# A change to a kernel

A Trainium2 kernel in raw Bass. Each change is traced through the code before it is run; then its result is given, and at the end why.

## The inputs

From the reference program:

~~~python
kernel_name = 'mk_cond_seq_d4_seqx_r4_bf9d7d'
~~~

The reference program's inputs, by name, type and shape:

~~~text
x: float32 [4, 512, 288]
cond_1152: float32 [4, 288]
L0_cond_w_adaln: float32 [288, 1728]
L0_cond_b_adaln: float32 [1728]
L0_cond_w_qkv: float32 [288, 864]
L0_cond_b_qkv: float32 [864]
L0_cond_w_proj: float32 [288, 288]
L0_cond_b_proj: float32 [288]
L0_cond_w_gate: float32 [288, 4]
L0_cond_w1: float32 [4, 288, 1152]
L0_cond_b1: float32 [4, 1152]
L0_cond_w2: float32 [4, 1152, 288]
L0_cond_b2: float32 [4, 288]
L1_cond_qkv_w: float32 [288, 864]
L1_cond_qkv_b: float32 [864]
L1_cond_out_w: float32 [288, 288]
L1_cond_out_b: float32 [288]
L1_cond_w1: float32 [288, 1152]
L1_cond_b1: float32 [1152]
L1_cond_w2: float32 [1152, 288]
L1_cond_b2: float32 [288]
L1_cond_ada_w: float32 [288, 1728]
L1_cond_ada_b: float32 [1728]
L2_cond_W_qkv: float32 [288, 864]
L2_cond_b_qkv: float32 [864]
L2_cond_W_proj: float32 [288, 288]
L2_cond_b_proj: float32 [288]
L2_cond_W_fc1: float32 [288, 1152]
L2_cond_b_fc1: float32 [1152]
L2_cond_W_fc2: float32 [1152, 288]
L2_cond_b_fc2: float32 [288]
L2_cond_W_ada: float32 [288, 1728]
L2_cond_b_ada: float32 [1728]
L3_cond_P: float32 [288, 64]
L3_cond_W: float32 [2016, 288]
L3_cond_b: float32 [2016]
~~~

## The kernel

This version passes the check below. Parts that the changes do not touch are left out, as marked.

~~~python
import concourse.bass as bass
from concourse import mybir
from contextlib import ExitStack
F32 = mybir.dt.float32
F32R = mybir.dt.float32r
BF16 = mybir.dt.bfloat16
I32 = mybir.dt.int32
ALU = mybir.AluOpType
ACT = mybir.ActivationFunctionType
AX = mybir.AxisListType
ADD = bass.bass_isa.ReduceOp.add
B, N, C = 4, 512, 288
TOK = B * N
HEADS, HD = 16, 18
HID = 4 * C
EXPERTS = 4
LAYERS = 3
P = 128
TT = N // P
NT = TOK // P
KC = C // P
TAIL = C - KC * P
T3 = 3 * TAIL
TB = T3 + 2
HG = HEADS // 4
QKC = 2 * C
QN = (QKC + P - 1) // P
HM = HID // P
STK = 6 * HD
MODW = 3 * C // 2
# ... lines 31 to 33 left out
UNITS = B * HM
# ... lines 35 to 41 left out
SQUARINGS = 16
RSQRT_SEED = float(0x5F3759DF - (1 << 30) - (1 << 22))
# ... lines 44 to 55 stand in the diff
FIRST = len(TAIL_STEPS) - O_STEPS
def build(nc, x, cond, layers, l3_P, l3_W, l3_b, out):
    ctx = ExitStack()
    with ctx:
        BASE = (nc.sbuf_base + 31) // 32 * 32
        top = [BASE]
        def at(name, shape, dt, offset):
            return nc.alloc_sbuf_tensor_at(name, shape, dt, offset=offset)
# ... lines 64 to 73 left out
        XR = new("residual", [P, NT, C], F32)
        xo = region(2 * KC * TOK * 4)
        XS = at("x_split", [P, B, 2, KC, N], F32R, xo)
        OT = at("o_t", [P, B * HG, N], F32, xo)
        XT = new("x_tail", [TB, TOK], F32R)
        ra = region(32768)
# ... lines 80 to 82 left out
        OH_ = at("o_hi", [P, KC, N], F32R, ra + 5632)
        FX = at("x_mod", [P, KC + 1, N], F32, ra + 16384)
        OL = at("o_lo", [P, KC, N], F32R, ra + 22528)
        OX = at("o_tail", [TB, N], F32R, ra + 26624)
        QR = at("qk_r", [P, 2, N], F32, ra + 28672)
# ... lines 88 to 102 left out
        GG = at("u_rot", [P, KC + 1, B * D3], F32, UT0 + 4352)
        rb = region(59392)
# ... lines 105 to 114 stand in the diff
        W2H = at("w2_hi", [P, HM, C], F32R, rb + 23040)
        W2L = at("w2_lo", [P, HM, C], F32R, rb + 33408)
        TA = at("attn_branch", [P, 2, C], F32, rb + 56064)
        HH = at("hid_hi", [P, 3, N], F32R, rb + 43776)
# ... lines 119 to 125 stand in the diff
        RAWP = RAWB[:, 0:3 * C].rearrange("p (k n) -> p k n", k=3)
        RAW2 = RAWB[:, :].rearrange("p (k n) -> p k n", k=HM)
        WPH = new("wproj_hi", [P, KC, C], F32R)
        WPL = new("wproj_lo", [P, KC, C], F32R)
        WPT = new("wproj_tail", [TB, C], F32R)
        GMSA = new("gate_msa", [P, B, C], F32)
# ... lines 132 to 138 stand in the diff
        RST = new("rstd", [P, NT], F32)
        RSH = new("minus_half_var", [P, TT], F32)
# ... lines 141 to 145 left out
        SC = new("silu_c", [97, 3, B], F32)
# ... lines 147 to 158 left out
        QX = new("qr_rows", [D3, 2, C], F32)
# ... lines 160 to 172 left out
        psum = ctx.enter_context(nc.psum_tensor("psum", [P, 8, 512], F32))
        def bk(i):
            return psum[:, i, :]
        QKD = [nc.dram_tensor(f"qk_parts_d{l}", [3, B, QKC, N], BF16, kind="Internal").ap() for l in range(LAYERS)]
        ONED = nc.dram_tensor("ones_d", [HG, 16, P], BF16, kind="Internal").ap()
        GD = [nc.dram_tensor(f"mods_d{l}", [6, B, C], F32, kind="Internal").ap() for l in range(LAYERS)]
        VD = nc.dram_tensor("skew_d", [B, SKEW], F32, kind="Internal").ap()
        SCD = nc.dram_tensor("silu_d", [B, C], F32, kind="Internal").ap()
        def sem(name):
            return ctx.enter_context(nc.semaphore(name))
        s_x = [sem(f"x_loaded{b}") for b in range(B)]
        s_in = sem("cond_loaded")
        s_ra = sem("raw_a_loaded")
        s_rb = sem("raw_b_loaded")
        s_wg = sem("wgate_loaded")
        s_cst = sem("constants_made")
# ... lines 189 to 195 stand in the diff
        s_gd = sem("gate_rows_stored")
        s_gm = sem("gate_msa_loaded")
        s_gl = sem("gate_mlp_loaded")
        s_mc_ = sem("mod_cols_made")
        s_wsp = sem("weight_hi_made")
# ... lines 201 to 204 left out
        s_fx = sem("x_modulated")
# ... lines 206 to 208 left out
        s_p1 = sem("qk_part0")
        s_r1 = sem("qk_rest")
        s_p2 = sem("qk_part1")
        s_p3 = sem("qk_part2")
        s_pd = [sem(f"qk_parts_stored{i}") for i in range(PARTS)]
        s_vm = sem("v_products")
        s_v = sem("v_copied")
        s_one = sem("ones_stored")
        s_or = sem("ones_row_loaded")
# ... lines 218 to 232 left out
        s_xr = sem("ffn_added")
# ... lines 234 to 243 left out
        s_ev = sem("ffn_copied")
# ... lines 245 to 263 left out
        s_fin = sem("last_added")
        s_out = sem("stored")
# ... lines 266 to 277 stand in the diff
            return 6 if u < UNITS - HM else 2
        def steps_beside(j):
# ... lines 280 to 293 left out
        def sets_of(l):
            return [f for f, (a, _) in enumerate(SETS) if a == l]
        def steps_of(l):
            return UNITS * len(sets_of(l))
        def split_pieces(l, j):
            f, u = first_set(l) + j // UNITS, j % UNITS
            pieces, more = [], f != sets_of(l)[-1]
            if more and u >= UNITS - HM:
                pieces.append(("1", f + 1, u - (UNITS - HM)))
            if more and u >= UNITS - HM + 3:
                pieces.append(("2", f + 1, u - (UNITS - HM + 3)))
            if f != first_set(l) and u < 3:
                pieces.append(("2", f, HM - 3 + u))
# ... lines 307 to 318 stand in the diff
        def loads(order):
            total, res = 0, {}
# ... lines 321 to 334 left out
        RA, RB = loads(order_a), loads(order_b)
        def split_terms(H, L, T, XHi, XLo, XTa, wc, xc, tail):
            terms = []
            for c in range(KC):
                terms += [(H[:, c, wc], XHi[:, c, xc]), (L[:, c, wc], XHi[:, c, xc]), (H[:, c, wc], XLo[:, c, xc])]
            return terms + [(T[0:tail, wc], XTa[0:tail, xc])]
        def ada(l):
            return [ADA0, ADA[1]] if l == 0 else ADA
        def gate_rows(g):
            return (slice(0, B), 4, slice(192 * g, 192 * g + C))
        QKV_CHUNKS = [(RAWQ[:, c, :], WQH[:, c, :]) for c in range(KC)] + [(RAWQ[0:TB, KC, :], WQT[:, :])]
        def qkv_cols(w, i, by_channel):
            cols = w[:, C * i:C * (i + 1)]
            if i == 2:
                return cols
            if by_channel:
                return cols.rearrange("p (g d h) -> p g d h", g=HG, h=4)
            return cols.rearrange("p (g h d) -> p g d h", g=HG, d=HD)
        block = ctx.enter_context(nc.Block())
        @block.sync
        def _(sp):
# ... lines 356 to 373 left out
            def load_w1(f):
                w1, b1, _, _ = ffn_weights(f)
                load_k288(RAW1, w1, b1, s_ra)
            def load_w2(f):
                _, _, w2, b2 = ffn_weights(f)
                sp.dma_start(RAW2, w2.rearrange("(k p) n -> p k n", p=P)).then_inc(s_rb, 16)
# ... lines 380 to 389 stand in the diff
                        dst = MODC[:, l, :, 2 * h:2 * h + 2, :].rearrange("p c v b -> p c (v b)")
                        for c in range(KC):
                            sp.dma_start(dst[:, c, :], src[:, :, P * c:P * c + P].rearrange("v b p -> p (v b)")).then_inc(s_ml, 16)
# ... lines 393 to 399 stand in the diff
                    sp.dma_start(SC[0:96, k, :], cond[:, 96 * k:96 * k + 96].rearrange("b p -> p b")).then_inc(s_in, 16)
            load_ada(0, 0)
            for b in range(B):
                sp.dma_start(XR[:, TT * b:TT * b + TT, :], x_v[b]).then_inc(s_x[b], 16)
                if b == 1:
                    sp.wait_ge(s_ra, RA["a", 0])
                    load_k288(RAWQ, layers[0]["qkv_w"], layers[0]["qkv_b"], s_ra)
# ... lines 407 to 416 left out
            with nc.allow_non_contiguous_dma("columns of the condition"):
                for k in range(3):
                    sp.dma_start(SCD[:, 96 * k:96 * k + 96].rearrange("b p -> p b"), SC[0:96, k, :]).then_inc(s_scd, 16)
            for l in range(LAYERS):
# ... lines 421 to 423 left out
                def load_stacks(bb, g):
                    for j, q, count in PART_RUNS:
                        place = slice(HD * j, HD * (j + count))
                        rows = [QKD[l][:, bass.ds(bb, 1), C * w + 4 * HD * g:C * w + 4 * HD * (g + 1), :].rearrange("a o (d h) t -> a (o d) (h t)", h=4) for w in range(2)]
                        sp.dma_start(Q6[place, g, :, :].rearrange("p h t -> p (h t)"), rows[0][q:q + 1].to_broadcast([count, HD, 4 * N]).rearrange("a d n -> d a n")).then_inc(s_ld[g], 16)
                        sp.dma_start(K6[place, g, :, :].rearrange("p h t -> p (h t)"), rows[1][0:count].rearrange("a d n -> d a n")).then_inc(s_ld[g], 16)
                def parts_stored(b):
                    for i in range(PARTS):
                        sp.wait_ge(s_pd[i], 16 * parts_in(l, b, i))
                ones = ONED.rearrange("g a p -> g (a p)").rearrange("(o g) (h n) -> o g h n", o=1, h=4)
                for b in range(B):
                    for m in range(QN):
# ... lines 436 to 454 stand in the diff
                        store_gates(0)
                def place_max(bb, g):
# ... lines 457 to 468 left out
                def ffn_loads():
                    if l + 1 < LAYERS:
                        store_gates(l + 1)
                        sp.wait_ge(s_mod, l + 2)
                    else:
                        sp.wait_ge(s_wl, split_no["p", l] + 1)
                    load_w1(f0)
# ... lines 476 to 482 stand in the diff
                        if not (last and g == 3):
                            place_max(bb + (g + 1) // 4, (g + 1) % 4)
                        if not (last and g >= 1) and not (g == 0 and beside):
                            sp.wait_ge(s_st, 256 * l + 16 * (4 * bb + g) + 1)
                            load_stacks(bb + (g + 3) // 4, (g + 3) % 4)
                        if g == 0 and beside:
                            beside()
# ... lines 490 to 495 left out
                for f in sets_of(l):
# ... lines 497 to 503 left out
                    if not last:
                        if f >= 1:
                            sp.wait_ge(s_ev, 16 * f)
# ... lines 507 to 509 left out
                    if f == f0 and l + 1 < LAYERS:
                        sp.wait_ge(s_xa, NT * (l + 1))
                        load_gate(l + 1, 0)
                    if f == V_SET - 1:
                        sp.wait_ge(s_lo, tn(0, 2, B - 1) + 1)
# ... lines 515 to 525 left out
                                sp.dma_start(UO[i:i + 1, :, i + 1:D3], VD[:, o:o + D3 - 1 - i].unsqueeze(0)).then_inc(s_uo, 16)
# ... lines 527 to 535 stand in the diff
                sp.dma_start(out_v[b], XR[:, TT * b:TT * b + TT, :]).then_inc(s_out, 16)
            sp.wait_ge(s_out, 16 * B)
        @block.gpsimd
        def _(gp):
# ... lines 540 to 560 left out
            def reflector(k):
                n, col = C - k, slice(k, k + 1)
                rows, pivot = QX[:, 0, k:C], QX[:, 1, 0:n]
# ... lines 564 to 615 left out
        def _(act):
            def mod_row(g):
                if g == 0:
                    act.wait_ge(s_m0, 2)
# ... lines 620 to 636 stand in the diff
                    act.activation(H[:, :, :], raw, ACT.Copy).then_inc(s_wsp, 1)
                else:
                    act.activation(H[:, :, :], raw[:, 0:KC, :], ACT.Copy)
                    act.activation(T[0:TB, :], raw[0:TB, KC, :], ACT.Copy).then_inc(s_wsp, 1)
            def split_hi_tile(kind, f, m):
                if kind == "1":
                    if m == 0:
                        act.wait_ge(s_ra, RA["1", f])
                    cols = slice(P * m, P * m + P)
                    act.activation(W1H[:, :, cols], RAW1[:, 0:KC, cols], ACT.Copy)
                    act.activation(W1T[0:TB, cols], RAW1[0:TB, KC, cols], ACT.Copy).then_inc(s_wsp, 1)
                else:
                    if m == 0:
                        act.wait_ge(s_rb, RB["2", f])
                    if m < HM - 1:
                        act.wait_ge(s_h2, (HM - 1) * (B * f - 1) + m + 1)
                    else:
                        act.wait_ge(s_f2, NT * f)
                    act.activation(W2H[:, m, :], RAW2[:, m, :], ACT.Copy).then_inc(s_wsp, 1)
            def turned(l, s, b, chunks=range(KC + 1)):
                n = tn(l, s, b)
                for c in chunks:
                    rows = P if c < KC else T3
                    act.wait_ge(s_tr, 3 * n + c + 1)
                    if n >= 1:
                        act.wait_ge(s_lo, n)
                    src = psum[0:rows, CHUNK_BANK[c], :]
                    if s == 1:
                        act.activation(FX[0:rows, c, :], src, ACT.Copy).then_inc(s_fx, 1)
                    else:
                        act.activation(FX[0:rows, c, :], src, ACT.Identity,
                                       bias=MODC[0:rows, l, c, s, b:b + 1], scale=MODC[0:rows, l, c, s + 1, b:b + 1]).then_inc(s_fx, 1)
                    act.wait_ge(s_fx, 3 * n + c + 1)
                    if s == 1:
                        if b >= 1:
                            act.wait_ge(s_pj, NT * l + TT * b)
                        dst = OH_[:, c, :] if c < KC else OX[0:T3, :]
                    else:
                        dst = XS[:, b, 0, c, :] if c < KC else XT[0:T3, N * b:N * b + N]
                    act.activation(dst, FX[0:rows, c, :], ACT.Copy).then_inc(s_hi, 1)
# ... lines 677 to 692 stand in the diff
                    qk_part1(i)
                    values(l, b, (0, 1))
                values(l, b, (2, 3))
            def values(l, b, tiles):
                for t in tiles:
                    i = NT * l + TT * b + t
                    act.wait_ge(s_vm, i + 1)
                    act.activation(V[:, TT * b + t, :], psum[:, 5 + i % 2, 0:C], ACT.Copy).then_inc(s_v, 1)
            def o_t(l, i):
                act.wait_ge(s_av, 64 * l + 4 * i + 4)
                act.activation(OT[:, bass.ds(i, 1), :].rearrange("p o n -> p (o n)"), bk(6), ACT.Copy).then_inc(s_ot, 1)
            def attention(l, bb, g, first=False):
                i = 4 * bb + g
                for v in range(16):
# ... lines 707 to 709 left out
                    if v == 8 and first:
                        for k in range(PARTS):
                            act.wait_ge(s_pd[k], 16 * parts_in(l, B - 1, k))
# ... lines 713 to 715 left out
            act.wait_ge(s_in, 48)
# ... lines 717 to 723 stand in the diff
                    mod_row(0)
                    qk_parts(l, 0)
                    turned(l, 0, 2)
                    mod_row(1)
                    qk_parts(l, 1)
                    turned(l, 0, 3)
                    act.wait_ge(s_wg, 64)
                    act.activation(WGH[:, :, :], WGR[:, 0:KC, :], ACT.Copy)
# ... lines 732 to 741 stand in the diff
                    mod_rows(l + 1)
# ... lines 743 to 748 left out
                f0, J = first_set(l), steps_of(l)
                act.wait_ge(s_ra, RA["1", f0])
# ... lines 751 to 753 left out
                for j in range(FIRST, J):
# ... lines 755 to 761 left out
                    if j == FIRST:
                        act.activation(W1T[0:TB, :], RAW1[0:TB, KC, :], ACT.Copy).then_inc(s_wsp, 1)
                    for b, k in steps_beside(j):
                        if k in (2, 8):
                            turned(l, 1 if k == 2 else 2, b, (0, 1))
                        if k in (3, 9):
                            turned(l, 1 if k == 3 else 2, b, (2,))
                    if j == -1:
                        act.activation(SCT[:, 0, :], SCT[:, 1, :], ACT.Gelu_apprx_tanh)
                        split_hi("2", f0, RAW2, W2H, None, s_rb, RB["2", f0])
                    for piece in split_pieces(l, j) if j >= 0 else ():
                        split_hi_tile(*piece)
                    if l == 0 and 0 <= j < UNITS and j % HM == 7:
# ... lines 775 to 780 stand in the diff
                        for b, first in enumerate(NEXT_UNIT):
                            if u == first + 2:
                                if b == 0:
                                    act.wait_ge(s_mc_, l + 3)
                                turned(l + 1, 0, b, (0, 1))
                            if u == first + 3:
                                turned(l + 1, 0, b, (2,))
            def last_x(b):
                for c in range(KC + 1):
                    rows = P if c < KC else TAIL
# ... lines 791 to 793 left out
                    act.activation(FX[0:rows, c, :], psum[0:rows, c, :], ACT.Copy).then_inc(s_zf, 1)
            last_x(0)
            for b in range(B):
# ... lines 797 to 799 left out
                act.activation(ZT[:, :], psum[0:D3, 3, :], ACT.Copy).then_inc(s_zc, 1)
# ... lines 801 to 803 left out
        def _(pe):
            def products(dst, terms, stop=True):
                for n, (a, r) in enumerate(terms):
                    i = pe.matmul(dst, a, r, start=(n == 0), stop=(n == len(terms) - 1))
                return i
# ... lines 809 to 812 left out
            def mod(n):
                if n == 0:
                    pe.wait_ge(s_ra, RA["a", 0])
                if n == MOD_HALF:
                    pe.wait_ge(s_rb, RB["a", 0])
                    pe.wait_ge(s_gr, 1)
                    pe.wait_ge(s_pt, 1)
                if n < 4 * (KC + 1):
                    v, c = divmod(n, KC + 1)
                    vec = (0, 1, 3, 4)[v]
                    rows = P if c < KC else TAIL
# ... lines 824 to 830 left out
                for k in range(3):
                    K = 97 if k == 0 else 96
                    w, c_ = ada(0)[vec // 3][0:K, k, cols], SC[0:K, k, :]
                    lhs, rhs = (w, c_) if n < 4 * (KC + 1) else (c_, w)
                    i = pe.matmul(psum[place], lhs, rhs, start=(k == 0), stop=(k == 2))
                if n in (MOD_HALF - 1, FIRST_MODS[-1]):
# ... lines 837 to 860 stand in the diff
                    rows = P if c < KC else T3
                    if c == 0:
                        pe.wait_ge(s_xn, n + 1)
                        if n >= 1:
                            pe.wait_ge(s_fx, 3 * n)
                    if c == 1 and l == 0 and s == 2 and b >= 1:
                        pe.wait_ge(s_lc, b)
                    if c == 2:
                        pe.wait_ge(s_fx, 3 * n + 1)
                    for t in range(TT):
                        i = pe.transpose(psum[0:rows, CHUNK_BANK[c], P * t:P * t + P], XN[n % 2][:, t, P * c:P * c + rows], IDN[:, :])
                    i.then_inc(s_tr, 1)
            def qkv(l, b, beside=None):
                pe.wait_ge(s_lo, tn(l, 0, b) + 1)
                for m in range(QN):
                    i = QN * (B * l + b) + m
                    if b == 0 and m == 0:
                        pe.wait_ge(s_wl, split_no["q", l, KC] + 1)
                    if b == 0 and m == KC:
                        pe.wait_ge(s_wl, split_no["q", l, 2 * KC + 1] + 1)
# ... lines 881 to 894 stand in the diff
                        pe.wait_ge(s_v, i - 1)
                    terms = split_terms(WQH, WQL, WQT, XS[:, b, 0], XS[:, b, 1], XT[:, N * b:N * b + N],
# ... lines 897 to 904 stand in the diff
                need = 128 * l + u
                if need > 0:
                    pe.wait_ge(s_mx, need)
                for j in range(2):
                    qt = 2 * (u % 2) + j
                    mm = pe.matmul(psum[:, 2 + j, :], Q6[0:STK, 0, u // 2, P * qt:P * qt + P], K6[0:STK, 0, u // 2, :], start=True, stop=True)
                mm.then_inc(s_s, 1)
# ... lines 912 to 1047 left out
            def u_step(n):
# ... lines 1049 to 1071 left out
                else:
                    for c in range(KC + 1):
                        rows = P if c < KC else TAIL
# ... lines 1075 to 1082 left out
            def turn_last(b):
                pe.wait_ge(s_xr, NT * (len(SETS) - 1) + TT * (b + 1))
                if b == 0:
                    pe.wait_ge(s_g, UNITS * len(SETS))
                    pe.wait_ge(s_pv, EXPM_STEPS + U_STEPS)
                for c in range(KC + 1):
                    rows = P if c < KC else TAIL
# ... lines 1090 to 1094 left out
            def change_last(b):
                pe.wait_ge(s_zc, b + 1)
                for t in range(TT):
                    if b == 0:
                        pe.wait_ge(s_ev, NT * len(SETS))
# ... lines 1100 to 1106 left out
            for l in range(LAYERS):
                if l == 0:
# ... lines 1109 to 1112 left out
                    turn(l, 0, 2)
                    for n in LAST_MODS:
                        mod(n)
                    qkv(l, 1)
                    turn(l, 0, 3)
# ... lines 1118 to 1131 stand in the diff
                attention(l, 0, 0, first=True)
                with pe.Fori(0, B - 1) as bb:
# ... lines 1134 to 1139 left out
                f0, J = first_set(l), steps_of(l)
# ... lines 1141 to 1164 left out
            for b in range(B):
                pe.wait_ge(s_zf, 3 * b + 3)
                for c in range(KC + 1):
                    rows = P if c < KC else TAIL
# ... lines 1169 to 1174 left out
        def _(dve):
# ... lines 1176 to 1180 left out
            def mods(vecs):
                early = 0 in vecs
# ... lines 1183 to 1195 left out
            def split_lo_qkv(l, w):
                for n, (raw, H) in enumerate(QKV_CHUNKS):
                    dve.wait_ge(s_wsp, split_no["q", l, (KC + 1) * w + n] + 1)
                    if n < KC:
                        L, rows = WQL[:, n, :], slice(0, P)
                    else:
                        L, rows = WQT[:, :], slice(2 * TAIL, T3 + 1)
                    dve.tensor_tensor(qkv_cols(L[rows], w, True), qkv_cols(raw[rows], w, False),
                                      qkv_cols(H[rows], w, True).bitcast(F32), ALU.subtract).then_inc(s_wl, 1)
# ... lines 1205 to 1212 left out
            def stats(b, l, s, tiles=range(TT)):
                for t in tiles:
                    i = dve.bn_stats(BN6[:, t, :], XR[:, TT * b + t, :])
                link(i)
                for t in tiles:
                    i = dve.bn_aggr(MV[:, TT * b + t, :], BN6[:, t, :])
                if tiles[-1] == TT - 1:
                    link(i)
                    rsqrt(slice(TT * b, TT * b + TT))
# ... lines 1222 to 1228 left out
            def normalise(l, s, b):
                n = tn(l, s, b)
                if s == 2 and b == 0:
                    dve.wait_ge(s_st, 256 * (l + 1))
                if n >= 2:
                    dve.wait_ge(s_tr, 3 * (n - 1))
                for t in range(TT):
                    i = dve.tensor_scalar(XN[n % 2][:, t, 0:C], XR[:, TT * b + t, :], MV[:, TT * b + t, 0:1], RST[:, TT * b + t:TT * b + t + 1],
                                          ALU.subtract, ALU.mult)
                link(i)
                tails(n)
# ... lines 1240 to 1243 left out
            def low(l, s, b):
                n = tn(l, s, b)
                dve.wait_ge(s_hi, 3 * n + 2)
                if s == 1:
                    H, L, T, cols = OH_[:, :, :], OL[:, :, :], OX, slice(0, N)
                    if b == 0:
                        dve.memset(OX[T3:TB, :].bitcast(F32), 1.0)
                    if b >= 1:
                        dve.wait_ge(s_pj, NT * l + TT * b)
                else:
                    H, L, T, cols = XS[:, b, 0], XS[:, b, 1], XT, slice(N * b, N * b + N)
                dve.tensor_tensor(L, FX[:, 0:KC, :], H.bitcast(F32), ALU.subtract)
                dve.wait_ge(s_hi, 3 * n + 3)
                dve.tensor_tensor(T[TAIL:2 * TAIL, cols], FX[TAIL:2 * TAIL, KC, :], T[TAIL:2 * TAIL, cols].bitcast(F32), ALU.subtract).then_inc(s_lo, 1)
# ... lines 1258 to 1282 stand in the diff
                dve.wait_ge(s_s, 128 * l + 8 * i + u + 1)
                o = 2 * (u % 2) if bank is None else bank
                dve.tensor_reduce(MX[:, g % 2, 2 * u:2 * u + 2], psum[:, o:o + 2, :], AX.X, ALU.max, negate=True).then_inc(s_mx, 1)
# ... lines 1286 to 1301 left out
            def o_rows(l, b, tiles):
# ... lines 1303 to 1315 left out
                if tiles[-1] == TT - 1:
                    dve.wait_ge(s_on, NT * l + TT * b + TT)
                    tails(n)
            def turned_o(l, chunks):
                n = tn(l, 1, 0)
                for c in chunks:
                    rows = P if c < KC else T3
# ... lines 1323 to 1329 left out
            def attn_add(l, b, tiles):
# ... lines 1331 to 1337 left out
                rows = XR[:, TT * b + tiles[0]:TT * b + tiles[-1] + 1, :]
# ... lines 1339 to 1358 left out
            def gate_ranks(b):
# ... lines 1360 to 1372 left out
                dve.tensor_tensor(lg, lg, cmp.unsqueeze(2).to_broadcast([P, TT, EXPERTS]), ALU.subtract).then_inc(s_cw, 1)
# ... lines 1374 to 1380 left out
            def split_lo_tile(kind, f, m):
                dve.wait_ge(s_wsp, split_done(kind, f, m))
                if kind == "2":
                    dve.tensor_tensor(W2L[:, m, :], RAW2[:, m, :], W2H[:, m, :].bitcast(F32), ALU.subtract).then_inc(s_wl, 1)
# ... lines 1385 to 1387 left out
                dve.tensor_tensor(W1T[2 * TAIL:T3 + 1, cols], RAW1[2 * TAIL:T3 + 1, KC, cols], W1T[2 * TAIL:T3 + 1, cols].bitcast(F32), ALU.subtract).then_inc(s_wl, 1)
            def hidden_parts(f, u):
# ... lines 1390 to 1401 left out
                dve.tensor_tensor(HL[:, m % 3, :], HF[:, i % 2, :], HH[:, m % 3, :].bitcast(F32), ALU.subtract).then_inc(s_h, 1)
            def ffn_take(f, b):
                grp = B * f + b
                l = SETS[f][0]
# ... lines 1406 to 1412 stand in the diff
            def ffn_add(f, b):
                l, e = SETS[f]
                if b == 0 and e == 0:
                    dve.wait_ge(s_gl, 16 * (l + 1))
                dve.wait_ge(s_ev, TT * (B * f + b + 1))
                for t in range(TT):
                    w = CW[:, TT * b + t, e:e + 1] if l == 0 else 1.0
                    i = dve.scalar_tensor_tensor(T1[:, t, :], T1[:, t, :], w, GMLP[:, b, :], ALU.mult, ALU.mult)
                link(i)
                dve.tensor_tensor(XR[:, TT * b:TT * b + TT, :], XR[:, TT * b:TT * b + TT, :], T1[:, :, :], ALU.add).then_inc(s_xr, TT)
                dve.wait_ge(s_xr, NT * f + TT * (b + 1))
                if f == sets_of(l)[-1] and l + 1 < LAYERS and b < B - 1:
                    stats(b, l + 1, 0)
# ... lines 1426 to 1511 left out
            dve.memset(XT[T3:TB, :].bitcast(F32), 1.0).then_inc(s_cst, 1)
# ... lines 1513 to 1525 left out
            for l in range(LAYERS):
                if l == 0:
                    split_lo_qkv(l, 0)
                    low(l, 0, 0)
                    split_lo_qkv(l, 1)
# ... lines 1531 to 1537 stand in the diff
                    low(l, 0, 2)
                    mods((2, 3))
                    normalise(l, 0, 3)
                    qkv(l, 1)
                    low(l, 0, 3)
                    dve.wait_ge(s_ce, 1)
                    dve.tensor_tensor(WGL[:, :, :], WGR[:, 0:KC, :], WGH[:, :, :].bitcast(F32), ALU.subtract)
                    dve.tensor_tensor(WGT[2 * TAIL:T3, :], WGR[2 * TAIL:T3, KC, :], WGT[2 * TAIL:T3, :].bitcast(F32), ALU.subtract).then_inc(s_wl2, 1)
# ... lines 1546 to 1558 stand in the diff
                dve.wait_ge(s_v, NT * (l + 1))
                stage(l, 0, 0)
                for u in range(8):
                    row_max(l, 0, 1, u)
# ... lines 1563 to 1565 left out
                f0, J = first_set(l), steps_of(l)
                for j in range(FIRST, J):
# ... lines 1568 to 1588 left out
                    if j == HM // 2 and l + 1 < LAYERS:
                        mod_cols(l + 1)
                    if l == 0 and 0 <= j < UNITS and j % HM == 5:
# ... lines 1592 to 1597 stand in the diff
                        for b, first in enumerate(NEXT_UNIT):
                            if u == first:
                                normalise(l + 1, 0, b)
                            if u == first + 3:
                                low(l + 1, 0, b)
# ... lines 1603 to 1641 left out
~~~

## The check

Each version is built for the chip and then run in the instruction-level simulator with its race detector on. The run must end, and the outputs must be finite and agree with the reference within bounds. A version can fail by a data race, a semaphore race, a deadlock, NaN or inf, wrong values, a read of memory that it has not written, or a refusal by the build. The simulator fills memory that was never written with NaN and refuses most reads of bytes that still belong to an earlier tile.

## Change 1, to the kernel above

~~~diff
--- before.py
+++ after.py
@@ -44,12 +44,12 @@
 RSQRT_STEPS = 3
 TINY = 1e-37
 CHUNK_BANK = (2, 3, 2)
-QK_BANK = (0, 1, 7)
 V_SET, EXPM_SET, U_SET = 1, 2, 5
 EXPM_UNIT, U_UNIT = 15, UNITS - HM
 PARTS = 5
 O_STEPS = 11
 NEXT_UNIT = (25, 27, 32)
+QKV_UNIT = (30, 32, 33)
 TAIL_STEPS = {(2, 2): 0, (2, 5): 1, (3, 0): 2, (3, 2): 3, (3, 4): 4, (3, 6): 5}
 P_UNIT = 31
 W1_UNIT = 8 - O_STEPS
@@ -105,10 +105,10 @@
         PE_ = at("probs", [P, TT, 4, N], F32, rb)
         VST = at("v_stage", [P, HG, TT, 4, 32], F32, rb + 32768)
         V = at("v", [P, NT, C], F32, rb + 40960)
-        WQH = at("wqkv_hi", [P, KC, 3 * C], F32R, rb)
-        WQL = at("wqkv_lo", [P, KC, 3 * C], F32R, rb + 6912)
-        WQT = at("wqkv_tail", [TB, 3 * C], F32R, rb + 13824)
-        PT = at("qk_parts", [P, PARTS, 3, N], BF16, rb + 17408)
+        WQH = at("wqkv_hi", [P, KC, HID], F32R, rb)
+        WQL = at("wqkv_lo", [P, KC, HID], F32R, rb + 9216)
+        WQT = at("wqkv_tail", [TB, HID], F32R, rb + 18432)
+        PT = [at("qk_parts", [P, 3, 3, N], BF16, rb + 23040), at("qk_parts_more", [P, 2, 3, N], BF16, ra + 22528)]
         W1H = at("w1_hi", [P, KC, HID], F32R, rb)
         W1L = at("w1_lo", [P, KC, HID], F32R, rb + 9216)
         W1T = at("w1_tail", [TB, HID], F32R, rb + 18432)
@@ -119,7 +119,7 @@
         HL = at("hid_lo", [P, 3, N], F32R, rb + 49920)
         RAWA = new("raw_a", [P, 3 * HID], F32)
         RAWB = new("raw_b", [P, HM * C], F32)
-        ADA0 = at("ada0", [P, 3, 3 * C], F32, rb + 17408)
+        ADA0 = at("ada0", [P, 3, 3 * C], F32, rb + 23040)
         ADA = [RAWA[:, 0:9 * C].rearrange("p (k n) -> p k n", k=3), RAWB[:, :].rearrange("p (k n) -> p k n", k=3)]
         RAWQ = RAWA[:, 0:9 * C].rearrange("p (k n) -> p k n", k=3)
         RAW1 = RAWA[:, :].rearrange("p (k n) -> p k n", k=3)
@@ -132,7 +132,8 @@
         GMLP = new("gate_mlp", [P, B, C], F32)
         B2B = new("b2_rows", [P, 2, C], F32)
         T1 = new("branch", [P, TT, C], F32)
-        GROW = at("mod_rows", [B, 6, C], F32, top[0] - TT * C * 4 - 2 * C * 4)
+        GROW = at("mod_rows", [P, MODW], F32, top[0] - TT * C * 4)
+        GATES = at("gate_rows", [B, 2, C], F32, top[0] - TT * C * 4 + MODW * 4)
         MODC = new("mod_cols", [P, LAYERS, KC + 1, 4, B], F32)
         MV = new("ln_stats", [P, NT, 2], F32)
         BN6 = new("bn6", [P, TT, 6], F32)
@@ -189,7 +190,6 @@
         s_sce = sem("exp_of_minus_c")
         s_sc = sem("silu_made")
         s_m0 = sem("first_mod_products")
-        s_mp = sem("mod_row_products")
         s_ml = sem("mod_cols_loaded")
         s_mod = sem("mod_products")
         s_gr = sem("gate_rows_copied")
@@ -266,12 +266,22 @@
         LOAD = 16 * 2 * len(PART_RUNS)
         def tn(l, s, b):
             return 12 * l + (b if s == 0 else 3 + s + 2 * b)
-        def qk_bank(b, m):
-            return QK_BANK[(QN * b + m) % 3]
+        def qk_bank(l, b, m):
+            return (0, 1, 3 if l >= 1 and b == 0 else 7)[(QN * b + m) % 3]
         def chunk(m):
             return min(P, QKC - P * m)
+        def part_slot(i):
+            b, m = i // QN % B, i % QN
+            return m % 3 if b == B - 1 else m
+        def part(i):
+            k = part_slot(i)
+            return PT[k // 3][0:chunk(i % QN), k % 3]
+        def parts_before(i, k):
+            return sum(part_slot(n) == k for n in range(i))
         def parts_in(l, b, k):
-            return (QN * (B * l + b + 1) - k + PARTS - 1) // PARTS
+            return parts_before(QN * (B * l + b + 1), k)
+        def mods_stored(l):
+            return 16 * (1 + 8 * l)
         def rows_copied(l):
             return 2 + 4 * l
         def add_unit(u):
@@ -307,12 +317,14 @@
             return pieces
         events = []
         for l in range(LAYERS):
-            events += [("q", l, i) for i in range(3 * (KC + 1))] + ([("p", l)] if l == 0 else [])
+            if l == 0:
+                events += [("q", l, i) for i in range(3 * (KC + 1))] + [("p", l)]
             events += [("1", first_set(l)), ("2", first_set(l))]
             for j in range(steps_of(l)):
                 events += split_pieces(l, j)
             if l + 1 < LAYERS:
-                events.append(("p", l + 1))
+                events += [("q", l + 1, i) for i in range(KC + 1)] + [("p", l + 1)]
+                events += [("q", l + 1, i) for i in range(KC + 1, 3 * (KC + 1))]
         split_no = {k: i for i, k in enumerate(events)}
         def split_done(kind, f, m):
             return split_no[(kind, f, m) if (kind, f, m) in split_no else (kind, f)] + 1
@@ -380,10 +392,15 @@
                 sp.dma_start(B2B[:, f % 2, :], b2.partition_broadcast(P)).then_inc(s_b2[f % 2], 16)
             def store_gates(l):
                 sp.wait_ge(s_gr, rows_copied(l))
-                vecs = slice(2, 6, 3) if l == 0 else slice(0, 6)
-                sp.dma_start(GD[l][vecs].rearrange("v b c -> b v c"), GROW[:, vecs, :]).then_inc(s_gd, 16)
+                if l == 0:
+                    sp.dma_start(GD[l][2:6:3].rearrange("v b c -> b v c"), GATES[:, :, :]).then_inc(s_gd, 16)
+                    return
+                for n in range(4):
+                    v, a = divmod(MODW * n, C)
+                    sp.dma_start(GD[l][v, :, a:C], GROW[32 * n:32 * n + B, 0:C - a]).then_inc(s_gd, 16)
+                    sp.dma_start(GD[l][v + 1, :, 0:MODW - C + a], GROW[32 * n:32 * n + B, C - a:MODW]).then_inc(s_gd, 16)
             def load_mods(l):
-                sp.wait_ge(s_gd, 16 * (l + 1))
+                sp.wait_ge(s_gd, mods_stored(l))
                 with nc.allow_non_contiguous_dma("columns of the modulation"):
                     for h in range(2):
                         src = GD[l][3 * h:3 * h + 2]
@@ -393,7 +410,7 @@
                         for r in range(3):
                             sp.dma_start(dst[r * TAIL:(r + 1) * TAIL, KC, :], src[:, :, KC * P:C].rearrange("v b p -> p (v b)")).then_inc(s_ml, 16)
             def load_gate(l, g):
-                sp.wait_ge(s_gd, 16 * (l + 1))
+                sp.wait_ge(s_gd, mods_stored(l))
                 sp.dma_start((GMSA, GMLP)[g][:, :, :], GD[l][2 + 3 * g].partition_broadcast(P)).then_inc((s_gm, s_gl)[g], 16)
             with nc.allow_non_contiguous_dma("columns of the condition"):
                 for k in range(3):
@@ -436,19 +453,24 @@
                         i = QN * (B * l + b) + m
                         sp.wait_ge(s_p3, i + 1)
                         sp.dma_start(QKD[l][:, b, P * m:P * m + chunk(m), :].rearrange("a p t -> p a t"),
-                                     PT[0:chunk(m), i % PARTS, :, :]).then_inc(s_pd[i % PARTS], 16)
-                        if (b, m) == (2, 2):
+                                     part(i)).then_inc(s_pd[part_slot(i)], 16)
+                        if (b, m) == (2, 0):
                             sp.wait_ge(s_one, 16)
                             sp.wait_ge(s_tr, 3 * tn(l, 1, 0))
                             sp.wait_ge(s_lo, tn(l, 1, 0))
                             parts_stored(0)
                             load_stacks(0, 0)
                             sp.dma_start(K6[STK:STK + 1, 0:3, :, :], ones[:, 0:3]).then_inc(s_or, 16)
+                        if (b, m) == (3, 0):
+                            parts_stored(2)
                         if (b, m) in ((3, 0), (3, 2)):
                             load_stacks(0, 1 + m // 2)
                     if l == 0 and b == 2:
                         sp.wait_ge(s_wl, split_no["p", 0] + 1)
                         load_ada(1, 1)
+                    if l >= 1 and b == 0:
+                        sp.wait_ge(s_xr, NT * (sets_of(l - 1)[-1] + 1))
+                        load_gate(l, 1)
                     if l == 0 and b == 0:
                         sp.wait_ge(s_mod, 1)
                         load_k288(RAWP, layers[0]["out_w"], layers[0]["out_b"], s_rb)
@@ -476,7 +498,7 @@
                     if f0 >= 2:
                         sp.wait_ge(s_ev, 16 * (f0 - 1))
                     if l + 1 < LAYERS:
-                        sp.wait_ge(s_gd, 16 * (l + 2))
+                        sp.wait_ge(s_gd, mods_stored(l + 1))
                     load_w2(f0)
                 def attention_loads(bb, last, beside=None):
                     for g in range(HG):
@@ -527,9 +549,6 @@
                 if l + 2 < LAYERS:
                     sp.wait_ge(s_wl, split_no["p", l + 1] + 1)
                     load_ada(l + 2, 1)
-                if l + 1 < LAYERS:
-                    sp.wait_ge(s_xr, NT * (sets_of(l)[-1] + 1))
-                    load_gate(l + 1, 1)
             out_v = out.rearrange("b (t p) c -> b p t c", p=P)
             for b in range(B):
                 sp.wait_ge(s_fin, TT * (b + 1))
@@ -620,17 +639,17 @@
                 else:
                     act.wait_ge(s_mod, 1)
                     act.wait_ge(s_mc_, 2)
-                act.activation(GROW[:, 2 + 3 * g, :], psum[gate_rows(g)], ACT.Copy).then_inc(s_gr, 1)
+                act.activation(GATES[:, g, :], psum[gate_rows(g)], ACT.Copy).then_inc(s_gr, 1)
             def mod_rows(l):
-                rows = GROW[:, :, :].rearrange("b v c -> b (v c)")
+                act.wait_ge(s_mod, l + 1)
                 for n in range(4):
-                    act.wait_ge(s_mp, 4 * (l - 1) + n + 1)
-                    act.activation(rows[:, MODW * n:MODW * n + MODW], psum[0:B, 4 + n, 0:MODW], ACT.Copy).then_inc(s_gr, 1)
-            def split_hi_qkv(l):
-                act.wait_ge(s_ra, RA["q", l])
-                for w in range(3):
-                    for raw, H in QKV_CHUNKS:
-                        act.activation(qkv_cols(H, w, True), qkv_cols(raw, w, False), ACT.Copy).then_inc(s_wsp, 1)
+                    rows = slice(32 * n, 32 * n + B)
+                    act.activation(GROW[rows, :], psum[rows, 4, 0:MODW], ACT.Copy).then_inc(s_gr, 1)
+            def split_hi_qkv(l, w):
+                if w == 0:
+                    act.wait_ge(s_ra, RA["q", l])
+                for raw, H in QKV_CHUNKS:
+                    act.activation(qkv_cols(H, w, True), qkv_cols(raw, w, False), ACT.Copy).then_inc(s_wsp, 1)
             def split_hi(kind, n, raw, H, T, s, value):
                 act.wait_ge(s, value)
                 if T is None:
@@ -677,16 +696,19 @@
             def qk_part1(i):
                 act.wait_ge(s_r1, i + 1)
                 r = slice(0, chunk(i % QN))
-                act.activation(PT[r, i % PARTS, 1, :], QR[r, i % 2, :], ACT.Copy).then_inc(s_p2, 1)
+                act.activation(part(i)[:, 1, :], QR[r, i % 2, :], ACT.Copy).then_inc(s_p2, 1)
             def qk_parts(l, b):
                 for m in range(QN):
                     i = QN * (B * l + b) + m
+                    if l >= 1 and b == 2 and m <= KC:
+                        turned(l, 0, 3, (m,))
                     if m == QN - 1 and b < B - 1:
                         values(l, b, (0, 1))
                     act.wait_ge(s_qk, i + 1)
-                    if i >= PARTS:
-                        act.wait_ge(s_pd[i % PARTS], 16 * (i // PARTS))
-                    act.activation(PT[0:chunk(m), i % PARTS, 0, :], psum[0:chunk(m), qk_bank(b, m), :], ACT.Copy).then_inc(s_p1, 1)
+                    k = part_slot(i)
+                    if parts_before(i, k) >= 1:
+                        act.wait_ge(s_pd[k], 16 * parts_before(i, k))
+                    act.activation(part(i)[:, 0, :], psum[0:chunk(m), qk_bank(l, b, m), :], ACT.Copy).then_inc(s_p1, 1)
                     if b >= 1 or m >= 1:
                         qk_part1(i - 1)
                 if b == B - 1:
@@ -717,7 +739,8 @@
             act.activation(SCT[:, 0, :], SC[0:96, :, :].rearrange("p k b -> p (k b)"), ACT.Exp, scale=-1.0).then_inc(s_sce, 1)
             for l in range(LAYERS):
                 if l == 0:
-                    split_hi_qkv(l)
+                    for w in range(3):
+                        split_hi_qkv(l, w)
                     act.wait_ge(s_mc_, 1)
                     turned(l, 0, 0)
                     turned(l, 0, 1)
@@ -732,10 +755,8 @@
                     act.activation(WGT[:, :], WGR[0:T3, KC, :], ACT.Copy).then_inc(s_ce, 1)
                     split_hi("p", l, RAWP, WPH, WPT, s_rb, RB["p", l])
                 else:
-                    split_hi_qkv(l)
                     qk_parts(l, 0)
                     qk_parts(l, 1)
-                    turned(l, 0, 3)
                 qk_parts(l, 2)
                 qk_parts(l, 3)
                 if l + 1 < LAYERS:
@@ -775,6 +796,8 @@
                         act.wait_ge(s_cw, j // HM + 1)
                         tiles = slice(TT * (j // HM), TT * (j // HM + 1))
                         act.activation(CW[:, tiles, :], LG[:, tiles, :], ACT.Exp).then_inc(s_ce, 1)
+                    if l + 1 < LAYERS and j >= J - UNITS and u in QKV_UNIT:
+                        split_hi_qkv(l + 1, QKV_UNIT.index(u))
                     if l + 1 < LAYERS and j == J - UNITS + P_UNIT:
                         split_hi("p", l + 1, RAWP, WPH, WPT, s_rb, RB["p", l + 1])
                     if l + 1 < LAYERS and j >= J - UNITS:
@@ -837,24 +860,18 @@
                     i.then_inc(s_m0, 1)
                 if n == MOD_PRODUCTS - 1:
                     i.then_inc(s_mod, 1)
-            def mod_rows(l, u):
-                if u == 0:
-                    pe.wait_ge(s_v, NT * l)
-                    pe.wait_ge(s_ra, RA["a", l])
-                    pe.wait_ge(s_rb, RB["a", l])
-                    if l == 1:
-                        pe.wait_ge(s_gr, 2)
-                        pe.wait_ge(s_mc_, 2)
-                for j in range(12 * u // 8, 12 * (u + 1) // 8):
-                    n, k = divmod(j, 3)
+            def mod_rows(l):
+                pe.wait_ge(s_ra, RA["a", l])
+                pe.wait_ge(s_rb, RB["a", l])
+                if l == 1:
+                    pe.wait_ge(s_gr, 2)
+                    pe.wait_ge(s_mc_, 2)
+                for k in range(3):
                     K = 97 if k == 0 else 96
-                    w = ada(l)[n // 2][0:K, k, MODW * (n % 2):MODW * (n % 2) + MODW]
-                    i = pe.matmul(psum[0:B, 4 + n, 0:MODW], SC[0:K, k, :], w, start=(k == 0), stop=(k == 2))
-                    if k == 2:
-                        i.then_inc(s_mp, 1)
-                if u == 7:
-                    pe.wait_ge(s_mp, 4 * l)
-                    pe.sem_inc(s_mod, 1)
+                    for n in range(4):
+                        w = ada(l)[n // 2][0:K, k, MODW * (n % 2):MODW * (n % 2) + MODW]
+                        i = pe.matmul(psum[32 * n:32 * n + B, 4, 0:MODW], SC[0:K, k, :], w, start=(k == 0), stop=(k == 2))
+                i.then_inc(s_mod, 1)
             def turn(l, s, b, chunks=range(KC + 1)):
                 n = tn(l, s, b)
                 for c in chunks:
@@ -881,14 +898,16 @@
                     if i >= 3:
                         pe.wait_ge(s_r1, i - 2)
                     if l >= 1 and b == 0 and m == 2:
-                        pe.wait_ge(s_ev, NT * (sets_of(l - 1)[-1] + 1))
+                        pe.wait_ge(s_fx, 3 * tn(l, 0, 2) + 2)
                     cols = slice(P * m, P * m + chunk(m))
-                    products(psum[0:chunk(m), qk_bank(b, m), :], split_terms(WQH, WQL, WQT, XS[:, b, 0], XS[:, b, 1], XT[:, N * b:N * b + N],
+                    products(psum[0:chunk(m), qk_bank(l, b, m), :], split_terms(WQH, WQL, WQT, XS[:, b, 0], XS[:, b, 1], XT[:, N * b:N * b + N],
                                                                              cols, slice(0, N), TB)).then_inc(s_qk, 1)
-                    if beside and m >= 1:
-                        beside(m - 1)
+                    if beside:
+                        beside(m)
                 if b == 0:
                     pe.wait_ge(s_wl, split_no["q", l, 3 * (KC + 1) - 1] + 1)
+                    if l >= 1:
+                        pe.wait_ge(s_ev, NT * (sets_of(l - 1)[-1] + 1))
                 for t in range(TT):
                     i = NT * l + TT * b + t
                     if i >= 2:
@@ -897,8 +916,10 @@
                                         slice(2 * C, 3 * C), slice(P * t, P * t + P), TB)
                     products(psum[:, 5 + i % 2, 0:C], [(r, a) for a, r in terms]).then_inc(s_vm, 1)
                     if beside:
-                        beside(QN - 1 + t)
+                        beside(QN + t)
             def early_scores(l, u):
+                if u < 0:
+                    return
                 if u == 0:
                     pe.wait_ge(s_fx, 3 * tn(l, 1, 0))
                     pe.wait_ge(s_ld[0], LOAD * (B * l + 1))
@@ -1118,14 +1139,14 @@
                 else:
                     qkv(l, 0)
                     qkv(l, 1)
-                    turn(l, 0, 3)
-                qkv(l, 2)
-                qkv(l, 3, lambda u: early_scores(l, u))
+                    turn(l, 0, 3, (0, 1))
+                qkv(l, 2, lambda n: turn(l, 0, 3, (2,)) if l >= 1 and n == 0 else None)
+                qkv(l, 3, lambda n: early_scores(l, n - 1))
                 pe.wait_ge(s_r1, QN * B * (l + 1))
                 for u in range(8):
                     scores(l, 0, 1, u)
-                    if l + 1 < LAYERS:
-                        mod_rows(l + 1, u)
+                    if l + 1 < LAYERS and u == 1:
+                        mod_rows(l + 1)
                 pe.wait_ge(s_v, NT * (l + 1))
                 if l + 1 < LAYERS:
                     pe.wait_ge(s_gr, rows_copied(l + 1))
@@ -1258,25 +1279,27 @@
             def qk_part2(i):
                 dve.wait_ge(s_p2, i + 1)
                 r = slice(0, chunk(i % QN))
-                dve.tensor_tensor(PT[r, i % PARTS, 2, :], QR[r, i % 2, :], PT[r, i % PARTS, 1, :], ALU.subtract).then_inc(s_p3, 1)
+                dve.tensor_tensor(part(i)[:, 2, :], QR[r, i % 2, :], part(i)[:, 1, :], ALU.subtract).then_inc(s_p3, 1)
             def qkv(l, b, beside=None, early=False):
                 for m in range(QN):
                     i = QN * (B * l + b) + m
-                    if beside and m == KC:
-                        beside()
+                    if beside:
+                        beside(m)
+                    if early and m >= 2:
+                        row_max(l, 0, 0, m - 2, 2)
                     dve.wait_ge(s_p1, i + 1)
                     if i >= 2:
                         dve.wait_ge(s_p3, i - 1)
                     r = slice(0, chunk(m))
-                    dve.tensor_tensor(QR[r, i % 2, :], psum[r, qk_bank(b, m), :], PT[r, i % PARTS, 0, :], ALU.subtract).then_inc(s_r1, 1)
+                    dve.tensor_tensor(QR[r, i % 2, :], psum[r, qk_bank(l, b, m), :], part(i)[:, 0, :], ALU.subtract).then_inc(s_r1, 1)
                     if b >= 1 or m >= 1:
                         qk_part2(i - 1)
-                    if early and m >= 2:
-                        row_max(l, 0, 0, m - 2, 2)
+                if early:
+                    row_max(l, 0, 0, QN - 2, 2)
                 if b == B - 1:
                     qk_part2(i)
                 if early:
-                    for u in range(QN - 2, 8):
+                    for u in range(QN - 1, 8):
                         row_max(l, 0, 0, u, 2)
             def row_max(l, bb, g, u, bank=None):
                 i = 4 * bb + g
@@ -1406,7 +1429,7 @@
                 if b == 0:
                     dve.wait_ge(s_b2[f % 2], 16 * (f // 2 + 1))
                     if f == first_set(l) and l + 1 < LAYERS:
-                        dve.wait_ge(s_gd, 16 * (l + 2))
+                        dve.wait_ge(s_gd, mods_stored(l + 1))
                 for t in range(TT):
                     dve.wait_ge(s_f2, TT * grp + t + 1)
                     dve.tensor_tensor(T1[:, t, :], psum[:, 4 + t, 0:C], B2B[:, f % 2, :], ALU.add).then_inc(s_ev, 1)
@@ -1531,7 +1554,7 @@
                     split_lo_qkv(l, 2)
                     first_stats(2)
                     low(l, 0, 1)
-                    qkv(l, 0, lambda: normalise(l, 0, 2))
+                    qkv(l, 0, lambda m: normalise(l, 0, 2) if m == KC else None)
                     dve.wait_ge(s_pq, 1)
                     dve.tensor_copy(QX[:, 0, :], psum[0:D3, 4, 0:C]).then_inc(s_pt, 1)
                     first_stats(3)
@@ -1546,13 +1569,15 @@
                     split_lo(("p", l), RAWP, WPH, WPL, WPT)
                     qkv(l, 2)
                 else:
-                    for w in range(3):
-                        split_lo_qkv(l, w)
+                    def last_batch(m):
+                        if m == 1:
+                            ffn_add(sets_of(l - 1)[-1], B - 1)
+                        if m == 3:
+                            stats(B - 1, l, 0)
                     ffn_take(sets_of(l - 1)[-1], B - 1)
-                    ffn_add(sets_of(l - 1)[-1], B - 1)
-                    qkv(l, 0, lambda: stats(B - 1, l, 0))
-                    qkv(l, 1, lambda: normalise(l, 0, B - 1))
-                    qkv(l, 2, lambda: low(l, 0, B - 1))
+                    qkv(l, 0, last_batch)
+                    qkv(l, 1, lambda m: normalise(l, 0, B - 1) if m == 0 else None)
+                    qkv(l, 2, lambda m: low(l, 0, B - 1) if m == 2 else None)
                 link(dve.memset(VST[:, :, :, :, HD:32], 0.0))
                 link(dve.memset(VST[:, :, :, :, HD:HD + 1], 1.0))
                 qkv(l, 3, early=True)
@@ -1592,6 +1617,8 @@
                         gate_ranks(j // HM)
                     if l == 0 and 0 <= j < UNITS and j % HM == 8:
                         gate_weights(j // HM)
+                    if l + 1 < LAYERS and j >= J - UNITS and u - 1 in QKV_UNIT:
+                        split_lo_qkv(l + 1, QKV_UNIT.index(u - 1))
                     if l + 1 < LAYERS and j == J - UNITS + P_UNIT:
                         split_lo(("p", l + 1), RAWP, WPH, WPL, WPT)
                     if l + 1 < LAYERS and j >= J - UNITS:
~~~

### Trace

1. The hunks in order:
- QK_BANK is dropped; QKV_UNIT = (30, 32, 33) is new.
- WQH/WQL/WQT take W1's layout. PT splits: slots 0-2 at rb+23040, slots 3-4 at ra+22528. ADA0 moves to rb+23040.
- GROW becomes [128, 432] and GATES is new, both over T1. s_mp goes.
- qk_bank, part_slot, part, parts_before, parts_in, mods_stored and the event order change.
- sync: store_gates uses eight DMAs; s_gd values; first stack load and ones row move from (2,2) to (2,0); parts_stored(2) is added; load_gate(l,1) moves.
- ACT: mod_rows, split_hi_qkv per w, part addresses, turned(l,0,3) inside qk_parts.
- PE: mod_rows in bank 4, bank 3 for b=0, s_ev wait moved, early_scores shifted.
- DVE: besides by m, row_max moved, ffn_add delayed, low qkv splits moved.

2. Sizes. WQH is 2·1152·4 = 9216 bytes, WQL likewise, WQT 4608, ending at rb+23040. PT[0] is 3·3·512·2 = 9216, ending at rb+32256, below VST at 32768. PT[1] is 6144: ra+22528..28672, ending where QR starts. ADA0 is 10368, ending at rb+33408. GROW takes 1728 of T1's 4608, GATES 2304 more, ending at 4032. Everything fits.

3. Does the mod store place every column? n=0: (v,a)=(0,0), columns 0:288, then v=1 0:144. n=1: (1,144), v=1 144:288, then v=2 0:288. n=2 and n=3 repeat for v=3,4,5. s_gd reaches 16, 144, 272, equal to mods_stored(0,1,2). s_gr is 2, 6, 10, equal to rows_copied. ffn_take waits for mods_stored(l+1) before writing T1. This closes.

4. Does bank 4 mix the four groups? Outputs start at partitions 0, 32, 64, 96, and groups interleave over k. The Trainium skill's PSUM page says the first matmul clears bits over the bank times the quadrants written, so different quadrants are independent. Earlier readers of bank 4: for l=0, `pe.wait_ge(s_gr, 2)` and `s_mc_` 2; for l=1, ffn_take, covered by the s_ev wait now before the values of b=0. Closed.

5. Banks of qkv for l>=1. b=0: 0,1,3,0,1; b=1: 7,0,1,7,0; b=2: 1,7,0,1,7. Bank 3 at m=2 needs turned(l,0,2) c=1 read: `s_fx, 3 * tn + 2` gives that. Bank 7 first comes at b=1, after s_ev. Banks 2 and 3 of turn(l,0,3) miss b=2's banks. Closed.

6. Can turn(l,0,3) deadlock? PE turns c=0,1, then b=2 m=0 products, then c=2, waiting s_fx 3n+1. ACT at m=0 does turned c=0 before waiting s_qk, giving it. ACT m=1 does c=1, m=2 does c=2. DVE low at m=2 needs s_hi 3n+2, then 3n+3; neither needs DVE's m=2 residual. No cycle.

7. Early scores: PE issues S0 after m=1, S1 after m=2 (needs max 0), S2 after m=3, S3 after m=4. DVE does max 0 before residual 2, max 1 before residual 3, max 2 before residual 4, then max 3. The waits advance.

8. QKV weights over W1: w=0 covers columns 0..287 (tiles 0-2), w=1 to 575 (tile 4), w=2 to 863 (tile 6). In the last batch those tiles serve units 29, 31 and 33. The writes sit at 30, 32 and 33. The ACT wait at the head of each step is left out; a GELU of unit 33 before the write would settle it. Nothing printed contradicts that.

9. Part slots. b=0,1,2 use slots 0..4; b=3 uses 0,1,2,0,1. ACT waits `s_pd[k] >= 16 * parts_before(i, k)`, so each slot's previous store has completed before it is overwritten. At b=2 m=3, slot 3, that wait only covers the store of b=1 m=3.

10. What shares ra+22528..28672? OL and OX do, later in attention, after all stacks are loaded. The stacks matter too: each of Q6 and K6, read as [.., HG, 4, N] in bf16, is 4·4096 = 16384 bytes, and two make exactly `region(32768)`. Their declarations are left out. Printed clues put K6 at ra+16384: the first stack load waits for `s_lo, tn(l, 1, 0)`, the last reader of FX at ra+16384; the ones row is loaded early only for `K6[STK:STK + 1, 0:3]`, leaving out group 3, which at ra+16384+12288 = ra+28672 is exactly QR, still in use; and the new parts_stored(2) precedes the load of group 1, whose bytes ra+20480..24576 reach into the new slots.

11. With that placement, follow the ones row. At (b,m) == (2,0) sync issues `sp.dma_start(K6[STK:STK + 1, 0:3, :, :], ones[:, 0:3])`. STK = 108, so partition 108 is written over ra+16384..28672. Its waits are the step's own s_p3, then s_one, s_tr, s_lo and parts_stored(0).

12. Slot 3 of b=2: i%5 = 3, chunk(3) = min(128, 576-384) = 128, so ACT writes `part(i)[:, 0, :]` on partitions 0..127 from ra+22528, and the slot runs to ra+25600. Partition 108 is inside. ACT waits s_qk and `s_pd[3]` for b=1 only; it never waits s_or or anything after sync's (2,0) DMA. The DMA does not wait for slot 3 of batch 2 either: parts_stored(2) comes only at (3,0), after the ones row has been issued. Either order also harms data: ones spoil the parts of row 108, or the parts spoil ones of groups 1 and 2.

13. Could a chain order them? s_lo 12l+4 comes from DVE low at b=2 m=2 for l>=1; ACT's m=3 copy follows from PE's product and does not depend on sync's (2,0) DMA. The group-0 stack load lies in 16384..20480 and misses the slots; groups 1 and 2 are guarded by parts_stored(2). Only the ones row is unguarded. At l=0 the same pair exists.

14. Forecast. The banks, counts and mod rows close. The remaining fault is the ones-row DMA against the b=2 slot 3 writes at partition 108, unordered on every schedule, subject to K6's address, inferred from group 3 matching QR. A race report would come before any value comparison.

Verdict before the run: it fails with a data race (chance of passing: 27 in 100).

### Result

The version failed with a data race.

~~~text
RaceCondition: Single-core race (core 0)
WRITE(k_stack_54) without proper synchronization with prior op READ(qk_parts_more_84) which is DVE instruction #176, but this WRITE is only synchronized with DVE instructions through #173. The current op is SDMA packets on HWDGE queue of SP (qSPDynamicHW) engines 0 (#52 on engine 0).
Prior Instruction I-17939 : DVE TensorTensor wait:S[qk_part2]>=12 out=[dt.float32@qk_r_61_set+512:[[1024, 128], [1, 512]]] in=[dt.float32@psum_set+512:[[4096, 128], [1, 512]], dt.bfloat16@qk_parts_more_84_set:[[3072, 128], [1, 512]]] op=AluOpType.subtract  update:S[qk_rest]++1
Current Instruction I-221 :  SP DMACopy out=[dt.bfloat16@k_stack_54_set+884736:[[8192, 1], [1, 6144]]] in=[dt.bfloat16@ones_d_set:[[6144, 1], [1, 6144]]] queue=qSPDynamicHW mode=Copy oob_is_err=True cce_op=AluOpType.bypass single_packet=False ant_dge_precooked=True  update:S[ones_row_loaded]+=16
~~~

## Trying a fix

Steps 11 and 12 found it. WRITE(k_stack_54) is the ones row, +884736 = 108 · 8192; the DVE read waiting for qk_part2 >= 12 is residual i = 13, slot 3, in layer 0. The row must follow `parts_stored(2)`, which covers slots 3 and 4 and already guards group 1.

~~~diff
--- before.py
+++ after.py
@@ -461,7 +461,7 @@
                             parts_stored(0)
                             load_stacks(0, 0)
-                            sp.dma_start(K6[STK:STK + 1, 0:3, :, :], ones[:, 0:3]).then_inc(s_or, 16)
                         if (b, m) == (3, 0):
                             parts_stored(2)
+                            sp.dma_start(K6[STK:STK + 1, 0:3, :, :], ones[:, 0:3]).then_inc(s_or, 16)
                         if (b, m) in ((3, 0), (3, 2)):
                             load_stacks(0, 1 + m // 2)
~~~

Each counted store follows ACT's writes and DVE's reads of its slot, and batch 3 uses only slots 0 to 2, so nothing writes slots 3 and 4 beneath the ones row afterwards. The number of increments of `s_or` is unchanged. Early scores read only rows 0 to 107, so the later issue should stall nothing. The risk is a second fault that this race hid, likely in the left-out step waits around `QKV_UNIT` or in layer 1. Chance of passing: 75 in 100.

The patched version passed the check.

The run confirms that the ones row behind `parts_stored(2)` removes the race, and that no fault hid behind it in the simulator; the patched version was not run on a chip. The patch cures the fault. It gives up the early issue at (2, 0), so the row no longer overlaps batch 2's later parts, and keeps the rest of the change. The try's risk in the step waits was a guess at left-out lines. Its sentence that nothing writes slots 3 and 4 afterwards holds only for batch 3's parts: `OL`, `OX` and the next layer's parts write these bytes again.

## Why change 1 failed

The rule comes from the code and the message: a DMA that overwrites bytes another engine's instructions use must wait for the last of those instructions. Before the change `PT` lay at `rb + 17408`, away from the stack, so the early ones row needed no such wait.

The Trainium skill's DMA page says the issuing sequencer does any waiting, so a chip could also get ones in the parts of row 108 or parts in the ones row. Not run on a chip.

The trace in hindsight. The forecast was right. Steps 10 to 13 decided it, and they hold: the shared bytes, partition 108 inside slot 3's 128 rows, and `parts_stored(2)` coming after the ones row. As the prior operation the message names DVE's read of slot 3, where steps 12 and 14 spoke of the writes.

Step 10 inferred K6's place, since its declaration is left out. The message settles the overlap, though it prints no base address. Step 8 rested on a left-out ACT wait, and the patched version, which keeps those lines, passed.

To carry over. When a buffer is moved onto bytes that a later DMA fills, check every DMA into that range, including one-row constant fills issued early, for a wait that covers the buffer's last reader and its last store.
